# Graph attention layer with normalisation, residual and a per-node arithmetic network

A Trainium2 kernel in raw Bass, and a series of changes to it. Each change is traced through the code, then its result is given.

`project` normalises node rows and multiplies them by the weights, `prepare` builds tables of window bases and softmax shifts, and a branch on the graph picks `attend_any` or `attend_windows`. In `attend_windows` the edges run in groups of seven tiles through four slots: gathers fill `gathered`, the vector engine builds `member` and the messages, the tensor engine transposes `member`, looks up `edge_dst` and sums messages per node, and the scalar engine takes exponentials and evacuates PSUM. PSUM banks 0 to 3 hold the sums, 4 and 5 `member_t`, 6 `coef` and `node_no`, 7 `edge_dst`. Each engine walks the groups in its own order, and counting semaphores such as `d["member"]`, `d["memberT"]`, `d["edge_dst"]` and `d["msg"]` order the engines. `finish` then normalises the sums, adds the residual and runs the small network in chunks of four node tiles.

## The inputs

The reference program's inputs, by name, type and shape:

~~~text
x: float32 [6250, 512]
src: int32 [100000]
dst: int32 [100000]
edge_attr_8: float32 [100000, 8]
L0_gnn_W: float32 [512, 512]
L0_gnn_b: float32 [512]
L0_gnn_w_att_src: float32 [8, 64]
L0_gnn_w_att_dst: float32 [8, 64]
L0_ffn_Wa: float32 [3, 160, 160]
L0_ffn_ba: float32 [3, 160]
L0_ffn_Ws: float32 [3, 160, 160]
L0_ffn_bs: float32 [3, 160]
~~~

## The kernel

This version passes the check below. Parts that the changes do not touch are left out, as marked.

~~~python
from contextlib import ExitStack
import concourse.bass as bass
import numpy as np
from concourse import mybir
F32 = mybir.dt.float32
I32 = mybir.dt.int32
BF16 = mybir.dt.bfloat16
ALU = mybir.AluOpType
ACT = mybir.ActivationFunctionType
AX = mybir.AxisListType.X
P = 128
N, D, HEADS, E = 6250, 512, 8, 100000
HD = D // HEADS
SLOPE = 0.2
EPS = 1e-5
NODE_TILES = -(-N // P)
NODES = NODE_TILES * P
ROWS = NODES + P
NOWHERE = NODES
DC = D // P
HALF = D // 2 + HEADS // 2
ROW = 2 * HALF
GROUP = 7
CARRY_ROW = 32
GROUP_EDGES = P * GROUP - 1
GROUPS = -(-E // GROUP_EDGES)
EDGE_TILES = GROUPS * GROUP
TINY = 1e-30
FAR = 1 << 20
LOWEST = -3e38
SAFE_WIDTH = 64.0
RMAX = bass.bass_isa.ReduceOp.max
GE = 160
REM = GE - P
RESULT, CARRY_OUT = 100, 101
NIB_A, NIB_B, OP_ADD_IN, OP_SUB_IN = 0, 1, 35, 36
X_OP_ADD, X_OP_SUB = 105, 106
OPS_AT = 16
PAIRS = OPS_AT + 18
COMBOS = [(0, 0), (0, 1), (1, 0), (1, 1)]
OUTS = 6
CHUNK = 4
CHUNKS = NODE_TILES // CHUNK
# ... lines 44 to 47 left out
def rows_heads(rows):
    return rows.rearrange("p k (a w) -> p k a w", a=2)[:, :, :, D // 2:HALF]
def by_half(heads):
    return heads.rearrange("p (a h) -> p a h", a=2)
def tiles_by_half(heads):
    return heads.rearrange("p k (a h) -> p k a h", a=2)
# ... lines 54 to 63 left out
def reused(turn, slots=2):
    return not (isinstance(turn, int) and turn < slots)
def dma_count(turn, slot, slots=2):
    if isinstance(turn, int):
        return 16 * ((turn - slot) // slots + 1)
# ... lines 69 to 86 left out
def project(nc, top, banks, t, keep):
    with ExitStack() as ctx:
        def sb(name, shape, dt=F32):
            return ctx.enter_context(nc.sbuf_tensor(name, shape, dt))
        def sem(name):
            return top.enter_context(nc.semaphore(name))
# ... lines 93 to 131 left out
        CONSTS = 6 * 16
        last = NODE_TILES - 1
        with nc.Block() as block:
            @block.sync
            def _(sp):
# ... lines 137 to 144 left out
                load(1, 1)
                sp.dma_start(keep["ident"][:, :], t["ident"]).then_inc(s_const, 16)
                sp.dma_start(wt[:, :, :], t["wt"].rearrange("(c p) n -> p c n", p=P)).then_inc(s_const, 16)
                sp.dma_start(bias3[:, :], t["bias3"]).then_inc(s_const, 16)
# ... lines 149 to 170 left out
            def _(pool):
                nc.gpsimd.memset(zeros[:, :], 0.0).then_inc(s_zero, 1)
                nc.gpsimd.memset(ones3[:, :], 1.0).then_inc(s_set, 1)
                pool.wait_ge(s_const, CONSTS)
                for n, s in turns(pool, NODE_TILES):
                    pool.wait_ge(s_row, n + 1)
                    if reused(n):
                        pool.wait_ge(s_edst, n - 1)
                    nc.gpsimd.tensor_tensor(wide(prod_dst[:, s, :]), row_values(hrow[:, s, :]), wide(w_dst[:, :]),
                                            ALU.mult).then_inc(s_pdst, 1)
# ... lines 181 to 235 left out
            def _(pe):
                def gemm(n, s):
                    pe.wait_ge(s_xnT, n + 1)
                    if reused(n):
                        pe.wait_ge(s_row, n - 1)
                    nc.tensor.matmul(ps_h[s][:, :], ones3[:, :], bias_sum[2][:, :], start=True, stop=False)
                    for c in range(DC):
                        mm = nc.tensor.matmul(ps_h[s][:, :], xnT[:, s, c * P:(c + 1) * P], wt[:, c, :],
                                              start=False, stop=(c == DC - 1))
                    mm.then_inc(s_h, 1)
                def transpose(n, s):
                    pe.wait_ge(s_xn, n + 1)
                    if reused(n):
                        pe.wait_ge(s_xnT, n - 1)
                    for c in range(DC):
                        tr = nc.tensor.transpose(ps_t[s][:, c * P:(c + 1) * P], xn[:, s, c * P:(c + 1) * P],
                                                 keep["ident"][:, :])
                    tr.then_inc(s_tr, 1)
                pe.wait_ge(s_const, CONSTS)
                pe.wait_ge(s_set, 1)
                pe.wait_ge(s_bias, 3)
                for n, s in turns(pe, NODE_TILES):
                    transpose(n, s)
                    if reused(n, 1):
                        gemm(n - 1, 1 - s)
                gemm(last, 0)
            @block.scalar
            def _(act):
                def leaky(n, s):
                    act.wait_ge(s_h, n + 1)
                    if reused(n):
                        act.wait_ge(s_row, n - 1)
                    nc.scalar.activation(leak[:, s, :], ps_h[s][:, :], ACT.Copy, scale=SLOPE).then_inc(s_leak, 1)
                def sqrt(n, s):
                    act.wait_ge(s_ve, n + 1)
                    if reused(n):
                        act.wait_ge(s_rstd, n - 1)
                    nc.scalar.activation(std[:, s, :], var_eps[:, s, :], ACT.Sqrt).then_inc(s_std, 1)
                def keep_src(n, s):
                    act.wait_ge(s_esrc, n + 1)
                    nc.scalar.activation(by_half(keep["esrc"][:, bass.ds(n * HEADS, HEADS)]),
                                         row_heads(hrow[:, s, :]), ACT.Copy).then_inc(s_kept, 1)
                sqrt(0, 0)
                for n, s in turns(act, NODE_TILES):
                    act.wait_ge(s_tr, n + 1)
                    if reused(n):
                        act.wait_ge(s_h, n - 1)
                    nc.scalar.activation(xnT[:, s, :], ps_t[s][:, :], ACT.Copy).then_inc(s_xnT, 1)
                    if not (isinstance(n, int) and n == last):
                        sqrt(n + 1, 1 - s)
                    if reused(n):
                        keep_src(n - 2, s)
                    if reused(n, 1):
                        leaky(n - 1, 1 - s)
                leaky(last, 0)
                keep_src(last - 1, 1)
                keep_src(last, 0)
def attend_any(nc, top, banks, t, keep, branch_semaphores):
    with ExitStack() as ctx:
        def sb(name, shape, dt=F32):
            return ctx.enter_context(nc.sbuf_tensor(name, shape, dt))
        def sem(name):
            branch_semaphores.append(top.enter_context(nc.semaphore(name)))
            return branch_semaphores[-1]
# ... lines 300 to 340 left out
        with nc.Block() as block:
            @block.sync
            def _(sp):
                sp.dma_start(before[:, :], t["before"]).then_inc(s_load, 16)
            @block.gpsimd
            def _(pool):
                def gather(out, table, idx, semaphore):
                    pool.indirect_dma_start(out=out[:, :], out_offset=None, in_=table[:, :],
                                            in_offset=bass.IndirectOffsetOnAxis(ap=idx[:, :], axis=0)
                                            ).then_inc(semaphore, 16)
                def scatter(table, row, semaphore):
                    pool.indirect_dma_start(out=table[:, :],
                                            out_offset=bass.IndirectOffsetOnAxis(ap=put_idx[:, :], axis=0),
                                            in_=row[:, :], in_offset=None, bounds_check=ROWS - 1,
                                            oob_is_err=False).then_inc(semaphore, 16)
                for n in edge_turns(pool):
                    wait_alone(pool, s_src, n + 1, s_pool_on)
                    gather(grow, t["h"], src_idx, s_g)
                    wait_alone(pool, s_dst, n + 1, s_pool_on)
                    gather(arow, t["agg"], dst_idx, s_a)
                    gather(mrow, t["maxima"], dst_idx, s_m)
                    pool.wait_ge(s_put, n + 1)
                    wait_alone(pool, done["anew"], 2 * (n + 1), s_pool_on)
                    scatter(t["agg"], anew, s_ap)
                    scatter(t["maxima"], mnew, s_mp)
                    pool.wait_ge(s_ap, 16 * (n + 1))
                    pool.wait_ge(s_mp, 16 * (n + 1))
            @block.vector
            def _(dve):
# ... lines 370 to 372 left out
                for n in edge_turns(dve):
# ... lines 374 to 382 left out
                    dve.wait_ge(s_dc, n + 1)
                    nc.vector.tensor_copy(dst_wide[:, :], dcol[:, 0:1].to_broadcast([P, P])
                                          ).then_inc(done["dst_wide"], 1)
                    dve.wait_ge(done["dstT"], n + 1)
                    step("same", nc.vector.tensor_scalar(same[:, :], wide_t[:, 0:P], dcol[:, 0:1], None,
                                                         ALU.is_equal))
                    nc.vector.tensor_scalar(penalty[:, :], same[:, :], -1.0, -LOWEST, ALU.add,
                                            ALU.mult).then_inc(done["penalty"], 1)
# ... lines 391 to 396 left out
                    dve.wait_ge(s_m, 16 * (n + 1))
                    step("score", nc.vector.tensor_tensor(by_half(score[:, :]), row_heads(grow[:, :]),
                                                          by_half(mrow[:, HEADS:2 * HEADS]), ALU.add))
                    step("e", nc.vector.scalar_tensor_tensor(e[:, :], score[:, :], SLOPE, score[:, :], ALU.mult,
                                                             ALU.max))
                    nc.vector.tensor_copy(e_wide[:, :, :], e[:, :].unsqueeze(2).to_broadcast([P, HEADS, P])
                                          ).then_inc(done["e_wide"], 1)
                    dve.wait_ge(done["eT"], n + 1)
                    dve.wait_ge(done["penalty"], n + 1)
                    half = HEADS // 2
                    for b in range(2):
                        last = nc.vector.tensor_tensor(
                            masked[:, b * half:(b + 1) * half, :],
                            e_t[b][:, :].rearrange("p (h c) -> p h c", h=half),
                            penalty[:, :].unsqueeze(1).to_broadcast([P, half, P]), ALU.add)
                        if b == 0:
                            last.then_inc(done["masked"], 1)
# ... lines 414 to 425 left out
                    dve.wait_ge(done["exps"], n + 1)
                    step("coef", nc.vector.tensor_tensor(
                        coef[:, :], exps[:, HEADS:2 * HEADS],
                        dist[:, bass.ds(n, 1), :].rearrange("p o h -> p (o h)"), ALU.mult))
                    nc.vector.tensor_tensor(wide(msg[:, :]), row_values(grow[:, :]), over_values(coef[:, :]), ALU.mult
                                            ).then_inc(done["msg"], 1)
                    dve.wait_ge(s_a, 16 * (n + 1))
                    nc.vector.tensor_tensor(row_values(arow[:, :]), row_values(arow[:, :]),
# ... lines 434 to 436 left out
                    dve.wait_ge(s_scaled, 2 * (n + 1))
                    dve.wait_ge(done["sums"], n + 1)
                    nc.vector.tensor_tensor(row_values(anew[:, :]), row_values(arow[:, :]), wide(sums[:, :]), ALU.add
                                            ).then_inc(done["anew"], 1)
                    nc.vector.tensor_tensor(row_heads(anew[:, :]), row_heads(arow[:, :]),
                                            by_half(weights[:, 0:HEADS]), ALU.add).then_inc(done["anew"], 1)
            @block.scalar
            def _(act):
                for n in edge_turns(act):
                    act.wait_ge(done["diffs"], 2 * (n + 1))
                    nc.scalar.activation(exps[:, :], diffs[:, :], ACT.Exp).then_inc(done["exps"], 1)
            @block.tensor
            def _(pe):
                for n in edge_turns(pe):
                    pe.wait_ge(done["dst_wide"], n + 1)
                    nc.tensor.transpose(wide_t[:, 0:P], dst_wide[:, :], keep["ident"][:, :]
                                        ).then_inc(done["dstT"], 1)
                    pe.wait_ge(done["e_wide"], n + 1)
                    for h in range(HEADS):
                        k = h % (HEADS // 2)
                        last = nc.tensor.transpose(e_t[h // (HEADS // 2)][:, k * P:(k + 1) * P], e_wide[:, h, :],
                                                   keep["ident"][:, :])
                    last.then_inc(done["eT"], 1)
                    pe.wait_ge(done["msg"], n + 1)
                    nc.tensor.matmul(sums[:, :], same[:, :], msg[:, :], start=True, stop=True)
                    nc.tensor.matmul(weights[:, 0:HEADS], same[:, :], exps[:, HEADS:2 * HEADS], start=True,
                                     stop=True).then_inc(done["sums"], 1)
def prepare(nc, top, banks, t, keep):
    with ExitStack() as ctx:
        def sb(name, shape, dt=F32):
            return ctx.enter_context(nc.sbuf_tensor(name, shape, dt))
        def sem(name):
            return top.enter_context(nc.semaphore(name))
# ... lines 470 to 484 left out
        s_bases = sem("bases_spread")
        names = "base dstf rel_max esrc_max negated steps base_int excess far shift ed_copies zero_rows".split()
        d = {k: sem("prep_" + k) for k in names}
        s_chain = sem("prep_chain")
# ... lines 489 to 492 left out
        with nc.Block() as block:
            @block.sync
            def _(sp):
                sp.wait_ge(d["ed_copies"], 2)
                sp.wait_ge(d["zero_rows"], 3)
                sp.dma_start(t["maxima"].rearrange("(n p) c -> p n c", p=P), maxima[:, :, :]).then_inc(s_tab, 16)
                sp.wait_ge(parts["lo"], 1)
                sp.dma_start(t["shifts"].rearrange("(n p) c -> p n c", p=P),
                             shifts3[:, :, :, :].rearrange("p n q c -> p n (q c)")).then_inc(s_tab, 16)
                sp.wait_ge(s_tab, 32)
            @block.gpsimd
            def _(pool):
                pool.wait_ge(d["base"], 1)
                nc.gpsimd.partition_broadcast(keep["bases"][:, :], base_row[:, :]).then_inc(s_bases, 1)
                pool.wait_ge(d["rel_max"], 1)
                pool.wait_ge(d["esrc_max"], 1)
                pool.wait_ge(d["negated"], 2)
                nc.gpsimd.partition_all_reduce(reach[:, :], spread[:, :], P, RMAX).then_inc(s_all, 1)
            @block.vector
            def _(dve):
# ... lines 513 to 531 left out
                dve.wait_ge(d["dstf"], 1)
                step(nc.vector.tensor_tensor(rel, rel, keep["bases"][:, :].unsqueeze(2)
                                                    .to_broadcast(group_dst), ALU.subtract))
                step(nc.vector.memset(rel[CARRY_ROW:CARRY_ROW + 1, :, 0], 0.0))
                nc.vector.tensor_reduce(spread[:, 0:GROUPS], rel, AX, ALU.max).then_inc(d["rel_max"], 1)
# ... lines 537 to 545 left out
                step(nc.vector.tensor_tensor(
                    raised[:, :, :], edst, reach[:, G2:G2 + HEADS].unsqueeze(1)
                    .to_broadcast([P, NODE_TILES, HEADS]), ALU.add))
                nc.vector.scalar_tensor_tensor(shifts[:, 0:NODE_TILES, HEADS:], raised[:, :, :], SLOPE,
                                               raised[:, :, :], ALU.mult, ALU.max).then_inc(d["shift"], 1)
# ... lines 551 to 553 left out
                split3(nc.vector, dve.wait_ge, parts, shifts[:, :, :], shifts3[:, :, 0, :], shifts3[:, :, 1, :],
                       shifts3[:, :, 2, :], shifts_rest[:, :, :])
                step(nc.vector.tensor_tensor(width[:, :], reach[:, G2:G2 + HEADS],
                                                      reach[:, G2 + HEADS:], ALU.add))
                measures = (over[:, :], reach[:, 0:GROUPS], reach[:, GROUPS:G2], width[:, :])
                for i, measure in enumerate(measures):
                    nc.vector.tensor_reduce(excess[:, i:i + 1], measure, AX, ALU.max).then_inc(d["excess"], 1)
                dve.wait_ge(d["excess"], len(measures))
                for i, limit in enumerate((0.0, float(P - 1), 0.0, SAFE_WIDTH)):
                    nc.vector.tensor_scalar(keep["excess"][:, i:i + 1], excess[:, i:i + 1], limit, None, ALU.is_gt
                                            ).then_inc(d["far"], 1)
                dve.wait_ge(d["far"], len(measures))
                step(nc.vector.tensor_reduce(keep["general"][:, :], keep["excess"][:, :], AX, ALU.max))
def attend_windows(nc, top, psum, t, keep, branch_semaphores):
    with ExitStack() as ctx:
        def sb(name, shape, dt=F32):
            return ctx.enter_context(nc.sbuf_tensor(name, shape, dt))
        def sem(name):
            return branch_semaphores.pop() if branch_semaphores else top.enter_context(nc.semaphore(name))
        S = 4
        PARTS = 6 * HEADS
        gathered = sb("gathered", [P, S, GROUP, ROW])
        member = sb("member", [P, S, GROUP, P])
        memberT = sb("memberT", [P, S, GROUP, P], BF16)
        window = sb("window", [P, S, PARTS], BF16)
        at_dst = sb("at_dst", [P, GROUP, 2 * HEADS])
        score = sb("w_score", [P, GROUP, HEADS])
        leaky = sb("w_leaky", [P, GROUP, HEADS])
        diff = sb("w_diff", [P, S, GROUP, HEADS])
        summed = sb("summed", [P, S, ROW])
        node_sb = sb("node_no", [P, P])
        member_t = psum[:, 4:6, :].rearrange("p b c -> p (b c)")
        coef = psum[:, 6, 0:GROUP * HEADS]
        node_no = psum[:, 6, GROUP * HEADS:GROUP * HEADS + P]
        s_no, s_no_kept = sem("node_no_loaded"), sem("node_no_kept")
        s_pool_on = sem("w_pool_went_on")
        s_g = [sem(f"w_gathered{i}") for i in range(S)]
        s_put = [sem(f"w_stored{i}") for i in range(S)]
        s_carry = sem("w_carry_put")
        s_win = [sem(f"w_window_loaded{i}") for i in range(S)]
        names = ("member member_t memberT edge_dst at_dst score leaky diff ex coef msg sums evac").split()
        d = {k: sem("w_" + k) for k in names}
        def filled(g, per):
            return per * (g // S + 1)
        def sums_of(slot):
            return psum[:, 2 * (slot % 2):2 * (slot % 2) + 2, 0:HALF]
        def edge_dst(slot):
            return psum[:, 7, 0:GROUP * PARTS]
        def rounds(lead, drain):
            for u in range(-lead, GROUPS + drain):
                yield u, u % S
        def stage(u, slot, lag, do):
            if not 0 <= u - lag < GROUPS:
                return
            do(u - lag, (slot - lag) % S)
        def old(g, slots=S):
            return g >= slots
        with nc.Block() as block:
            @block.sync
            def _(sp):
                sp.dma_start(node_sb[:, :], t["node_no"]).then_inc(s_no, 16)
                def base_of(g):
                    return sp.value_load(keep["bases_int"][0:1, g:g + 1], min_val=0, max_val=NODES)
                def load_window(g, s):
                    base = base_of(g)
                    if old(g):
                        sp.wait_ge(d["edge_dst"], g - S + 1)
                    sp.dma_start(window[:, s, :], t["shifts"][bass.ds(base, P), :]).then_inc(s_win[s], 16)
                def store(g, s):
                    base = base_of(g)
                    if old(g, 1):
                        before = (s - 1) % S
                        sp.wait_ge(s_put[before], filled(g - 1, 16))
                    sp.wait_ge(d["evac"], g + 1)
                    sp.dma_start(t["agg"][bass.ds(base, P), :], summed[:, s, :]).then_inc(s_put[s], 16)
                def carry_in(g, s):
                    to = gathered[CARRY_ROW:CARRY_ROW + 1, s, 0, :]
                    if not old(g, 1):
                        sp.wait_ge(d["msg"], 1)
                        sp.dma_start(to, t["h"][NODES:NODES + 1, :]).then_inc(s_carry, 16)
                        return
                    base = base_of(g)
                    before = (s - 1) % S
                    sp.wait_ge(s_put[before], filled(g - 1, 16))
                    sp.wait_ge(d["msg"], g * GROUP + 1)
                    sp.dma_start(to, t["agg"][bass.ds(base, 1), :]).then_inc(s_carry, 16)
                for u, slot in rounds(2, 1):
                    stage(u, slot, -2, load_window)
                    stage(u, slot, 1, store)
                    stage(u, slot, 0, carry_in)
                for g in range(GROUPS - S, GROUPS):
                    sp.wait_ge(s_put[g % S], filled(g, 16))
            @block.gpsimd
            def _(pool):
                for g in range(GROUPS):
                    s = g % S
                    if old(g):
                        wait_alone(pool, d["sums"], g - S + 1, s_pool_on)
                    for j in range(GROUP):
                        pool.indirect_dma_start(
                            out=gathered[:, s, j, :], out_offset=None, in_=t["h"][:, :],
                            in_offset=bass.IndirectOffsetOnAxis(ap=keep["src"][:, g, j:j + 1], axis=0)
                        ).then_inc(s_g[s], 16)
            @block.vector
            def _(dve):
                def make_member(g, s):
                    if old(g):
                        dve.wait_ge(d["sums"], g - S + 1)
                    nc.vector.tensor_tensor(
                        member[:, s, :, :], node_no.unsqueeze(1).to_broadcast([P, GROUP, P]),
                        keep["rel"][:, g * GROUP:(g + 1) * GROUP].unsqueeze(2).to_broadcast([P, GROUP, P]),
                        ALU.is_equal).then_inc(d["member"], 1)
                def scores(g, s):
                    dve.wait_ge(d["edge_dst"], g + 1)
                    nc.vector.tensor_reduce(
                        at_dst[:, :, :], edge_dst(s).rearrange("p (j q c) -> p j c q", j=GROUP, q=3), AX, ALU.add
                    ).then_inc(d["at_dst"], 1)
                    dve.wait_ge(d["at_dst"], g + 1)
                    dve.wait_ge(s_g[s], filled(g, 16 * GROUP))
                    nc.vector.tensor_tensor(tiles_by_half(score[:, :, :]), rows_heads(gathered[:, s, :, :]),
                                            tiles_by_half(at_dst[:, :, 0:HEADS]), ALU.add).then_inc(d["score"], 1)
                    dve.wait_ge(d["score"], g + 1)
                    nc.vector.scalar_tensor_tensor(leaky[:, :, :], score[:, :, :], SLOPE, score[:, :, :], ALU.mult,
                                                   ALU.max).then_inc(d["leaky"], 1)
                    dve.wait_ge(d["leaky"], g + 1)
                    if old(g):
                        dve.wait_ge(d["ex"], g - S + 1)
                    nc.vector.tensor_tensor(diff[:, s, :, :], leaky[:, :, :], at_dst[:, :, HEADS:], ALU.subtract
                                            ).then_inc(d["diff"], 1)
                def messages(g, s):
                    dve.wait_ge(d["ex"], g + 1)
                    nc.vector.tensor_tensor(
                        tiles_by_half(coef.rearrange("p (j h) -> p j h", j=GROUP)), rows_heads(gathered[:, s, :, :]),
                        tiles_by_half(keep["dist"][:, g * GROUP:(g + 1) * GROUP, :]), ALU.mult
                    ).then_inc(d["coef"], 1)
                    dve.wait_ge(d["coef"], g + 1)
                    for j in range(GROUP):
                        values = row_values(gathered[:, s, j, :])
                        nc.vector.tensor_tensor(
                            values, values, by_half(coef[:, j * HEADS:(j + 1) * HEADS]).unsqueeze(3)
                            .to_broadcast([P, 2, HEADS // 2, HD]), ALU.mult).then_inc(d["msg"], 1)
                dve.wait_ge(s_no, 16)
                nc.vector.tensor_copy(node_no, node_sb[:, :]).then_inc(s_no_kept, 1)
                dve.wait_ge(s_no_kept, 1)
                for u, slot in rounds(1, 0):
                    stage(u, slot, 0, scores)
                    stage(u, slot, -1, make_member)
                    stage(u, slot, 0, messages)
            @block.tensor
            def _(pe):
                def transpose(g, s):
                    pe.wait_ge(d["member"], g + 1)
                    if old(g, 1):
                        pe.wait_ge(d["memberT"], g)
                    for j in range(GROUP):
                        last = nc.tensor.transpose(member_t[:, j * P:(j + 1) * P], member[:, s, j, :],
                                                   keep["ident"][:, :])
                    last.then_inc(d["member_t"], 1)
                def at_edges(g, s):
                    pe.wait_ge(d["memberT"], g + 1)
                    pe.wait_ge(s_win[s], filled(g, 16))
                    if old(g, 1):
                        pe.wait_ge(d["at_dst"], g)
                    for j in range(GROUP):
                        last = nc.tensor.matmul(edge_dst(s)[:, j * PARTS:(j + 1) * PARTS], memberT[:, s, j, :],
                                                window[:, s, :], start=True, stop=True)
                    last.then_inc(d["edge_dst"], 1)
                def add_tile(g, s, j, start, stop):
                    for a in range(2):
                        last = nc.tensor.matmul(sums_of(s)[:, a, :], member[:, s, j, :],
                                                gathered[:, s, j, a * HALF:(a + 1) * HALF], start=start, stop=stop)
                    return last
                def add_first(g, s):
                    pe.wait_ge(d["member"], g + 1)
                    if old(g, 2):
                        pe.wait_ge(d["evac"], g - 1)
                    for j in range(1, 5):
                        pe.wait_ge(d["msg"], g * GROUP + j + 1)
                        add_tile(g, s, j, j == 1, False)
                def add_rest(g, s):
                    for j in range(5, GROUP):
                        pe.wait_ge(d["msg"], g * GROUP + j + 1)
                        add_tile(g, s, j, False, False)
                    pe.wait_ge(s_carry, 16 * (g + 1))
                    add_tile(g, s, 0, False, True).then_inc(d["sums"], 1)
                for u, slot in rounds(1, 0):
                    stage(u, slot, -1, transpose)
                    stage(u, slot, 0, add_first)
                    stage(u, slot, -1, at_edges)
                    stage(u, slot, 0, add_rest)
            @block.scalar
            def _(act):
                def copy(out, in_):
                    return nc.scalar.activation(out, in_, ACT.Copy)
                def exps(g, s):
                    act.wait_ge(d["diff"], g + 1)
                    nc.scalar.activation(rows_heads(gathered[:, s, :, :]), tiles_by_half(diff[:, s, :, :]), ACT.Exp
                                         ).then_inc(d["ex"], 1)
                def turn_member(g, s):
                    act.wait_ge(d["member_t"], g + 1)
                    if old(g):
                        act.wait_ge(d["edge_dst"], g - S + 1)
                    copy(memberT[:, s, :, :], member_t[:, 0:GROUP * P].rearrange("p (j c) -> p j c", j=GROUP)
                         ).then_inc(d["memberT"], 1)
                def evacuate(g, s):
                    act.wait_ge(d["sums"], g + 1)
                    if old(g):
                        act.wait_ge(s_put[s], filled(g - S, 16))
                    copy(summed[:, s, :].rearrange("p (a w) -> p a w", a=2), sums_of(s)).then_inc(d["evac"], 1)
                for u, slot in rounds(1, 1):
                    stage(u, slot, 0, exps)
                    stage(u, slot, 1, evacuate)
                    stage(u, slot, -1, turn_member)
def finish(nc, top, banks, t, keep):
    with ExitStack() as ctx:
        def sb(name, shape, dt=F32):
            return ctx.enter_context(nc.sbuf_tensor(name, shape, dt))
        def sem(name):
            return top.enter_context(nc.semaphore(name))
        C = CHUNK
        w1 = sb("w1", [PAIRS, 5, P])
        w1_part = [sb(f"w1_part{i}", [PAIRS, 5, P], BF16) for i in range(3)]
        w1_rest = sb("w1_rest", [PAIRS, 5, P])
        w1_sum = [sb(f"w1_sum{i}", [PAIRS, 5, P], BF16) for i in range(3)]
        w1_pick = sb("w1_pick", [PAIRS, 3])
        w2 = sb("w2", [P, 13, P])
        w3 = sb("w3", [P, 5, 8])
        b2 = sb("b2", [P, 5])
        b3 = sb("b3", [P, 8])
        countdown = sb("countdown", [P, 64])
        digits = sb("digits", [P, 2, 16])
        x = sb("x_in", [P, 2, C, D])
        agg = sb("agg_in", [P, 2, C, ROW])
        y = sb("y", [P, 2, C, D])
# ... lines 788 to 799 left out
        ops_rest = sb("ops_rest", [P, C, 2])
        ident16 = sb("fident16", [P, P], BF16)
        flags = sb("flags", [P, C, 3])
        both = sb("both", [P, 2, C, 2])
# ... lines 804 to 826 left out
        parts = {k: sem("w1_" + k) for k in ("hi", "rest", "mid", "lo")}
        s_w1, s_i16 = sem("w1_split"), sem("fin_ident16_set")
        per_chunk = ("wsum rsum x1 var_eps std rstd res best first ops_hi ops_rest ops_mid ops_rest2 ops_lo "
                     "feats_nibbles flags both m_add all "
                     "m_sub active active2 feats_t featsT mm h1 h2 y3 v3 added subbed value clipped shifted "
                     "rounded carry carried").split()
        per_tile = "scaled stats mean_var y hits hot placed".split()
        d = {k: sem("fin_" + k) for k in per_chunk + per_tile}
        def chunks(eng):
# ... lines 836 to 841 left out
        LAST = NODE_TILES - CHUNKS * C
# ... lines 843 to 845 left out
        with nc.Block() as block:
            @block.sync
            def _(sp):
                for name, tile in (("w1", w1), ("w1_pick", w1_pick), ("w2", w2), ("w3", w3), ("b2", b2), ("b3", b3),
                                   ("countdown", countdown), ("digits", digits)):
                    whole = tile[:, :, :] if len(tile.shape) == 3 else tile[:, :]
                    sp.dma_start(whole, t[name]).then_inc(s_w, 16)
                def load(c, s, k):
                    if reused(c):
                        wait_alone(sp, d["res"], c - 1, s_sp_on)
                    rows = bass.ds(c * (C * P), k * P)
                    sp.dma_start(x[:, s, 0:k, :], t["x"][rows, :].rearrange("(k p) n -> p k n", p=P)
                                 ).then_inc(s_in[s], 16)
                    sp.dma_start(agg[:, s, 0:k, :], t["agg"][rows, :].rearrange("(k p) n -> p k n", p=P)
                                 ).then_inc(s_in[s], 16)
                def store(c, s, k):
                    wait_alone(sp, d["placed"], c * C + k, s_sp_on)
                    wait_alone(sp, d["carried"], c + 1, s_sp_on)
                    if k == C:
                        sp.dma_start(t["out"][bass.ds(c * (C * P), C * P), :].rearrange("(k p) n -> p k n", p=P),
                                     res[:, s, :, :]).then_inc(s_out[s], 16)
                    else:
                        rows = N - CHUNKS * C * P
                        sp.dma_start(t["out"][N - rows:N, :], res[0:rows, s, 0, :]).then_inc(s_out[s], 16)
                for c, s, k in chunks(sp):
                    load(c, s, k)
                    if reused(c, 3):
                        store(c - 3, 1 - s, C)
                store(CHUNKS - 2, 0, C)
                store(CHUNKS - 1, 1, C)
                store(CHUNKS, 0, NODE_TILES - CHUNKS * C)
                sp.wait_ge(s_out[0], dma_count(CHUNKS, 0))
                sp.wait_ge(s_out[1], dma_count(CHUNKS - 1, 1))
            @block.gpsimd
            def _(pool):
                def choose(c, s, k):
                    def need(name):
                        pool.wait_ge(d[name], c + 1)
                    need("flags")
                    mark, add, sub = (flags[:, 0:k, i] for i in range(3))
                    nc.gpsimd.tensor_tensor(picks[:, s, 0:k, 0], mark, add, ALU.mult).then_inc(d["m_add"], 1)
                    nc.gpsimd.tensor_tensor(both[:, s, 0:k, 0], mark, sub, ALU.mult).then_inc(d["both"], 1)
                    need("both")
                    nc.gpsimd.tensor_tensor(both[:, s, 0:k, 1], both[:, s, 0:k, 0], add, ALU.mult
                                            ).then_inc(d["all"], 1)
                    need("all")
                    nc.gpsimd.tensor_tensor(picks[:, s, 0:k, 1], both[:, s, 0:k, 0], both[:, s, 0:k, 1],
                                            ALU.subtract).then_inc(d["m_sub"], 1)
                    need("m_sub")
                    need("m_add")
                    nc.gpsimd.tensor_tensor(active[:, s, 0:k], picks[:, s, 0:k, 0], picks[:, s, 0:k, 1], ALU.add
                                            ).then_inc(d["active"], 1)
                    need("active")
                    nc.gpsimd.tensor_tensor(active2[:, s, 0:k], active[:, s, 0:k], active[:, s, 0:k], ALU.add).then_inc(d["active2"], 1)
                for c, s, k in chunks(pool):
                    pool.wait_ge(d["y"], c * C + k)
                    if reused(c):
                        pool.wait_ge(s_out[s], dma_count(c - 2, s))
                    nc.gpsimd.tensor_tensor(res[:, s, 0:k, :], x[:, s, 0:k, :], y[:, s, 0:k, :], ALU.add
                                            ).then_inc(d["res"], 1)
                    choose(c, s, k)
            @block.scalar
            def _(act):
                def sqrt(c, k):
                    act.wait_ge(d["var_eps"], c + 1)
                    nc.scalar.activation(std[:, 0:k], var_eps[:, 0:k], ACT.Sqrt).then_inc(d["std"], 1)
                def features(c, k):
                    w = k * P
                    act.wait_ge(d["feats_t"], c + 1)
                    if reused(c, 1):
                        act.wait_ge(d["mm"], 10 * (c - 1) + 5)
                    nc.scalar.activation(featsT[:, 0:w], feats_t[0:PAIRS, 0:w], ACT.Copy).then_inc(d["featsT"], 1)
                def relu1(c, k):
                    w = k * P
                    for i, g in enumerate(ORDER1):
                        act.wait_ge(d["mm"], 10 * c + i + 1)
                        nc.scalar.activation(h1[:, g, 0:w], layer[g][:, 0:w], ACT.Relu).then_inc(d["h1"], 1)
                def relu2(c, k, groups):
                    w = k * P
                    for g in groups:
                        act.wait_ge(d["mm"], 10 * c + 5 + g + 1)
                        if reused(c, 1):
                            act.wait_ge(d["y3"], c)
                        nc.scalar.activation(h2[:, g, 0:w], layer[(5 + g) % 6][:, 0:w], ACT.Relu,
                                             bias=b2[:, g:g + 1]).then_inc(d["h2"], 1)
                act.wait_ge(s_w, 8 * 16)
                nc.scalar.activation(ident16[:, :], keep["ident"][:, :], ACT.Copy).then_inc(s_i16, 1)
                sqrt(0, C)
                features(0, C)
                for c, s, k in chunks(act):
                    relu1(c, k)
                    if not is_last(c):
# ... lines 938 to 944 left out
                    relu2(c, k, (3, 4))
            @block.tensor
            def _(pe):
                def transpose(c, s, k):
                    for name in ("ops_hi", "ops_mid", "ops_lo"):
                        pe.wait_ge(d[name], c + 1)
                    if reused(c, 1):
                        pe.wait_ge(d["featsT"], c)
                    wait_alone(pe, d["feats_nibbles"], c + 1, s_pe_on)
                    for j in range(k):
                        last = nc.tensor.transpose(feats_t[0:PAIRS, j * P:(j + 1) * P], feats[:, s, j, :],
                                                   ident16[:, :])
                    last.then_inc(d["feats_t"], 1)
                def layer1(c, k):
                    w = k * P
                    pe.wait_ge(d["featsT"], c + 1)
                    for g in ORDER1:
                        if reused(c, 1) and g < 4:
                            pe.wait_ge(d["h2"], 5 * (c - 1) + g + 2)
                        nc.tensor.matmul(layer[g][:, 0:w], w1_sum[2][:, g, :], featsT[:, 0:w], start=True,
                                         stop=True).then_inc(d["mm"], 1)
                def layer2(c, k, groups):
# ... lines 967 to 990 left out
                pe.wait_ge(s_ones, 2)
                pe.wait_ge(s_i16, 1)
                pe.wait_ge(s_w1, 3)
                transpose(0, 0, C)
# ... lines 995 to 1010 left out
            def _(dve):
# ... lines 1012 to 1087 left out
                def tail(c, s, k):
# ... lines 1089 to 1117 left out
                    for j in range(k):
                        nc.vector.tensor_tensor(hot[:, j, :, :], digits[:, :, :],
                                                rounded[:, j, 0:2].unsqueeze(2).to_broadcast([P, 2, 16]),
                                                ALU.is_equal).then_inc(d["hot"], 1)
                    nc.vector.scalar_tensor_tensor(carry[:, 0:k], rounded[:, 0:k, 2], 0.5, active[:, s, 0:k],
                                                   ALU.is_gt, ALU.mult).then_inc(d["carry"], 1)
# ... lines 1124 to 1152 left out
ROUNDER = 1.5 * 2.0 ** 23
SHAPES = {
# ... lines 1155 to 1159 left out
def program(nc, t):
    with ExitStack() as top:
        def sb(name, shape, dt=F32):
            return top.enter_context(nc.sbuf_tensor("k_" + name, shape, dt))
        keep = {
# ... lines 1165 to 1172 left out
            "ident": top.enter_context(nc.sbuf_tensor("ident", [P, P], F32)),
            "esrc": top.enter_context(nc.sbuf_tensor("esrc", [P, NODE_TILES * HEADS], F32)),
            "edst": top.enter_context(nc.sbuf_tensor("edst", [P, NODE_TILES * HEADS], F32)),
        }
        psum = top.enter_context(nc.psum_tensor("bank", [P, 8, 512], F32))
        banks = [psum[:, i, :] for i in range(8)]
        t["h"] = nc.dram_tensor("table_h", (ROWS, ROW), F32).ap()
        t["agg"] = nc.dram_tensor("table_agg", (ROWS, ROW), F32).ap()
        t["maxima"] = nc.dram_tensor("table_maxima", (ROWS, 2 * HEADS), F32).ap()
        t["shifts"] = nc.dram_tensor("table_shifts", (ROWS, 6 * HEADS), BF16).ap()
# ... lines 1183 to 1188 left out
        with nc.Else():
            attend_windows(nc, top, psum, t, keep, branch_semaphores)
        finish(nc, top, banks, t, keep)
def layout(x, src, dst, edge_attr_8, L0_gnn_W, L0_gnn_b, L0_gnn_w_att_src, L0_gnn_w_att_dst,
# ... lines 1193 to 1247 left out
    a["countdown"] = np.broadcast_to(np.tile(16.0 - np.arange(16), 4).astype(np.float32), (P, 64))
    a["digits"] = np.broadcast_to(np.arange(16).astype(np.float32), (P, 2, 16))
    return a
def kernel(**inputs):
# ... lines 1252 to 1257 left out
    for name, shape in SHAPES.items():
        assert arrays["in_" + name].shape == shape, name
        dt = mybir.dt.from_np(arrays["in_" + name].dtype)
        t[name] = nc.dram_tensor("in_" + name, shape, dt, kind="ExternalInput").ap()
    t["out"] = nc.dram_tensor("out", (N, D), F32, kind="ExternalOutput").ap()
# ... lines 1263 to 1265 left out
~~~

## The check

Each version is built for the chip and then run in the instruction-level simulator with its race detector on. The run must end, and the outputs must be finite and agree with the reference within bounds. A version can fail by a data race (a PSUM bank conflict among them), a semaphore race, a deadlock, NaN or inf, wrong values, a read of memory that it has not written, or a refusal by the build. The simulator fills memory that was never written with NaN and refuses most reads of bytes that still belong to an earlier tile.

## Change 1, to the kernel above

~~~diff
--- before.py
+++ after.py
@@ -583,8 +583,8 @@
         summed = sb("summed", [P, S, ROW])
         node_sb = sb("node_no", [P, P])
         member_t = psum[:, 4:6, :].rearrange("p b c -> p (b c)")
-        coef = psum[:, 6, 0:GROUP * HEADS]
-        node_no = psum[:, 6, GROUP * HEADS:GROUP * HEADS + P]
+        coef = psum[:, 6, GROUP * PARTS:GROUP * PARTS + GROUP * HEADS]
+        node_no = psum[:, 7, GROUP * PARTS:GROUP * PARTS + P]
         s_no, s_no_kept = sem("node_no_loaded"), sem("node_no_kept")
         s_pool_on = sem("w_pool_went_on")
         s_g = [sem(f"w_gathered{i}") for i in range(S)]
@@ -598,7 +598,7 @@
         def sums_of(slot):
             return psum[:, 2 * (slot % 2):2 * (slot % 2) + 2, 0:HALF]
         def edge_dst(slot):
-            return psum[:, 7, 0:GROUP * PARTS]
+            return psum[:, 6 + slot % 2, 0:GROUP * PARTS]
         def rounds(lead, drain):
             for u in range(-lead, GROUPS + drain):
                 yield u, u % S
@@ -712,8 +712,8 @@
                 def at_edges(g, s):
                     pe.wait_ge(d["memberT"], g + 1)
                     pe.wait_ge(s_win[s], filled(g, 16))
-                    if old(g, 1):
-                        pe.wait_ge(d["at_dst"], g)
+                    if old(g, 2):
+                        pe.wait_ge(d["at_dst"], g - 1)
                     for j in range(GROUP):
                         last = nc.tensor.matmul(edge_dst(s)[:, j * PARTS:(j + 1) * PARTS], memberT[:, s, j, :],
                                                 window[:, s, :], start=True, stop=True)
~~~

The change alternates `edge_dst` between PSUM banks 6 and 7, moves `coef` and `node_no` behind it in those banks, and makes `at_edges` wait for `at_dst` one group further back. Two things are to be checked: whether `at_edges` never writes a bank while the vector engine accesses `coef` or `node_no` there, and whether each `edge_dst` bank has been read by `scores` before its next overwrite.

`coef` now holds columns 336 to 391 of bank 6, and `edge_dst` is bank `6 + slot % 2`, so `at_edges(2)` writes bank 6. On the tensor queue it follows `add_first(1)`, whose last wait, `pe.wait_ge(d["msg"], g * GROUP + j + 1)` with g = 1 and j = 4, asks for 12. `messages(1)` makes increments 8 to 14, and its multiplies for j = 5 and 6 still read `coef`. The other waits need `memberT` 3, the window and `at_dst` 1. `memberT` 3 leads back to `make_member(2)`, which the vector queue runs before `messages(1)`. Nothing orders those two multiplies before the matmuls. The Trainium skill's PSUM page forbids two engines in one bank and quadrant at once, disjoint columns included.

`node_no` is safe: `make_member(g)` ends before `at_edges(g)`, and `make_member(g + 1)` follows `scores(g)`. Bank reuse holds too: `at_edges(g)` overwrites the bank of group g - 2 and waits for `at_dst` g - 1, the reduce of `scores(g - 2)`. The data race is on `coef`, in bank 6.

Verdict: it fails with a data race.

Result: the version failed with a data race.

~~~text
PsumBankConflict: PSUM bank conflict (core 0): PE WRITE(bank) and the earlier DVE READ(bank) both use PSUM bank 6, partitions 0-31, and nothing orders them: the earlier instruction is DVE instruction #512 and engine PE is only synchronized with DVE instructions through #510. Two engines may not access one 2048-byte PSUM bank within the same 32-partition quadrant at the same time, reads included and whether or not their bytes overlap (here partitions 0-127 on DVE and 0-127 on PE): the bank is one single-ported RAM per partition and the hardware does not arbitrate. On trn2 the NEFF runs to completion and NRT reports TRAINIUM_NC_ERROR_TYPE_PSUM_COLLISION (NRT_EXEC_COMPLETED_WITH_ERR, code 1004), a colliding read can return corrupted data and a colliding Activation or DVE write is mostly dropped; measured for every pairing of a PE write, an Activation read or write and a DVE read or write in one block, clean across quadrants and across banks. Order the two with a semaphore wait, or put them on different banks. (neuron-cc's scheduler fences such pairs, in a pass concourse does not run; Tile serializes the accesses to each PSUM bank.)
[cut]
~~~

## Change 2, to the kernel above

~~~diff
--- before.py
+++ after.py
@@ -572,7 +572,9 @@
             return branch_semaphores.pop() if branch_semaphores else top.enter_context(nc.semaphore(name))
         S = 4
         PARTS = 6 * HEADS
+        ident16 = sb("ident16", [P, P], BF16)
         gathered = sb("gathered", [P, S, GROUP, ROW])
+        member16 = sb("member16", [P, S, GROUP, P], BF16)
         member = sb("member", [P, S, GROUP, P])
         memberT = sb("memberT", [P, S, GROUP, P], BF16)
         window = sb("window", [P, S, PARTS], BF16)
@@ -582,23 +584,24 @@
         diff = sb("w_diff", [P, S, GROUP, HEADS])
         summed = sb("summed", [P, S, ROW])
         node_sb = sb("node_no", [P, P])
-        member_t = psum[:, 4:6, :].rearrange("p b c -> p (b c)")
-        coef = psum[:, 6, 0:GROUP * HEADS]
-        node_no = psum[:, 6, GROUP * HEADS:GROUP * HEADS + P]
+        member_t = psum[:, 4, :].bitcast(BF16)
+        coef = psum[:, 5, 0:GROUP * HEADS]
+        node_no = psum[:, 5, GROUP * HEADS:GROUP * HEADS + P]
         s_no, s_no_kept = sem("node_no_loaded"), sem("node_no_kept")
         s_pool_on = sem("w_pool_went_on")
+        s_i16 = sem("ident16_set")
         s_g = [sem(f"w_gathered{i}") for i in range(S)]
         s_put = [sem(f"w_stored{i}") for i in range(S)]
         s_carry = sem("w_carry_put")
         s_win = [sem(f"w_window_loaded{i}") for i in range(S)]
-        names = ("member member_t memberT edge_dst at_dst score leaky diff ex coef msg sums evac").split()
+        names = ("member16 member member_t memberT edge_dst at_dst score leaky diff ex coef msg sums evac").split()
         d = {k: sem("w_" + k) for k in names}
         def filled(g, per):
             return per * (g // S + 1)
         def sums_of(slot):
             return psum[:, 2 * (slot % 2):2 * (slot % 2) + 2, 0:HALF]
         def edge_dst(slot):
-            return psum[:, 7, 0:GROUP * PARTS]
+            return psum[:, 6 + slot % 2, 0:GROUP * PARTS]
         def rounds(lead, drain):
             for u in range(-lead, GROUPS + drain):
                 yield u, u % S
@@ -706,14 +709,14 @@
                     if old(g, 1):
                         pe.wait_ge(d["memberT"], g)
                     for j in range(GROUP):
-                        last = nc.tensor.transpose(member_t[:, j * P:(j + 1) * P], member[:, s, j, :],
-                                                   keep["ident"][:, :])
+                        last = nc.tensor.transpose(member_t[:, j * P:(j + 1) * P], member16[:, s, j, :],
+                                                   ident16[:, :])
                     last.then_inc(d["member_t"], 1)
                 def at_edges(g, s):
                     pe.wait_ge(d["memberT"], g + 1)
                     pe.wait_ge(s_win[s], filled(g, 16))
-                    if old(g, 1):
-                        pe.wait_ge(d["at_dst"], g)
+                    if old(g, 2):
+                        pe.wait_ge(d["at_dst"], g - 1)
                     for j in range(GROUP):
                         last = nc.tensor.matmul(edge_dst(s)[:, j * PARTS:(j + 1) * PARTS], memberT[:, s, j, :],
                                                 window[:, s, :], start=True, stop=True)
@@ -749,6 +752,11 @@
                     act.wait_ge(d["diff"], g + 1)
                     nc.scalar.activation(rows_heads(gathered[:, s, :, :]), tiles_by_half(diff[:, s, :, :]), ACT.Exp
                                          ).then_inc(d["ex"], 1)
+                def widen_member(g, s):
+                    act.wait_ge(d["member16"], g + 1)
+                    if old(g):
+                        act.wait_ge(d["sums"], g - S + 1)
+                    copy(member[:, s, :, :], member16[:, s, :, :]).then_inc(d["member"], 1)
                 def turn_member(g, s):
                     act.wait_ge(d["member_t"], g + 1)
                     if old(g):
~~~

The change makes `transpose` read `member16` and `ident16` into a BF16 `member_t`, defines `widen_member`, alternates `edge_dst` between two banks, and moves `coef` and `node_no` to bank 5. Two things are to be checked: whether the `at_dst` wait in `at_edges` protects each `edge_dst` bank until `scores` has read it, and whether `member16` and `ident16` are written before `transpose` reads them.

`edge_dst` is bank 6 for even slots and bank 7 for odd ones, so `at_edges(g)` overwrites what group g - 2 left. Its wait is `pe.wait_ge(d["at_dst"], g - 1)`, and increment g - 1 comes from the reduce in `scores(g - 2)`. `coef` and `node_no` sit in bank 5, which only the vector engine touches. This place holds.

`ident16` is created by `sb("ident16", [P, P], BF16)` and is then named at one place only, as the identity of `nc.tensor.transpose`. No copy, DMA or memset writes it, and `s_i16` is neither incremented nor waited on. `make_member` still writes `member`, the F32 tensor, and increments `d["member"]`, so `transpose(0)` is released and reads `ident16`. The tensor's bytes come from SBUF that earlier functions' closed `ExitStack`s gave back, so the read finds another tile's leftovers or nothing.

`member16` is a second fault: no line writes it, and `widen_member` merely reads it and is never staged. The same first `transpose` call takes both operands.

Verdict: it reads memory that it has not written, or goes out of bounds.

Result: the version read memory that it had not written, or went out of bounds.

~~~text
RuntimeError: Attempt to read data for sbuf tensor ident16 (id: 81) accessed memory that's potentially conflicting with
  - wt (line 90, 
~~~

## Change 3, to the kernel above

~~~diff
--- before.py
+++ after.py
@@ -583,8 +583,8 @@
         summed = sb("summed", [P, S, ROW])
         node_sb = sb("node_no", [P, P])
         member_t = psum[:, 4:6, :].rearrange("p b c -> p (b c)")
-        coef = psum[:, 6, 0:GROUP * HEADS]
-        node_no = psum[:, 6, GROUP * HEADS:GROUP * HEADS + P]
+        coef = psum[:, 6, GROUP * PARTS:GROUP * PARTS + GROUP * HEADS]
+        node_no = psum[:, 7, GROUP * PARTS:GROUP * PARTS + P]
         s_no, s_no_kept = sem("node_no_loaded"), sem("node_no_kept")
         s_pool_on = sem("w_pool_went_on")
         s_g = [sem(f"w_gathered{i}") for i in range(S)]
~~~

The change moves `coef` to later columns of PSUM bank 6 and `node_no` into bank 7, behind the columns of `edge_dst`. Two things are to be checked: whether the columns of `edge_dst` and `node_no` are disjoint and fit within bank 7, and whether the matmuls of `at_edges` never write bank 7 while `make_member` reads `node_no` there.

`GROUP * PARTS` is 7 * 48 = 336. `edge_dst` takes columns 0 to 335 of bank 7 and `node_no` columns 336 to 463, out of 512 FP32 columns. `coef` takes 336 to 391 of bank 6, where only the vector engine works. The matmuls use `start=True`, but the Trainium skill's PSUM page says that this clears the written-bits of the bank and leaves unwritten bytes as they are. The columns are disjoint, and `node_no` keeps its values.

`at_edges(g)` waits for `memberT` g + 1. That increment is made by `turn_member(g)`, which waits for `transpose(g)`, which waits for `member` g + 1. So `make_member(g)` has finished reading `node_no`. The vector queue reaches `make_member(g + 1)` only after `scores(g)`, whose first line waits for `edge_dst` g + 1. The seventh matmul carries that increment, and matmuls complete in program order.

The reads of `scores` are fenced by `pe.wait_ge(d["at_dst"], g)`. Vector and tensor engines therefore take turns in bank 7.

Verdict: it passes the check.

Result: the version passed the check.

## Change 4, on top of change 3

~~~diff
--- before.py
+++ after.py
@@ -712,8 +712,8 @@
                 def at_edges(g, s):
                     pe.wait_ge(d["memberT"], g + 1)
                     pe.wait_ge(s_win[s], filled(g, 16))
-                    if old(g, 1):
-                        pe.wait_ge(d["at_dst"], g)
+                    if old(g, 2):
+                        pe.wait_ge(d["at_dst"], g - 1)
                     for j in range(GROUP):
                         last = nc.tensor.matmul(edge_dst(s)[:, j * PARTS:(j + 1) * PARTS], memberT[:, s, j, :],
                                                 window[:, s, :], start=True, stop=True)
~~~

The change makes `at_edges` wait for `at_dst` one group further back, while `edge_dst` stays in the single PSUM bank 7. Two things are to be checked: whether `scores` has finished reading `edge_dst` for one group before `at_edges` overwrites it for the next, and whether `make_member` is never reading `node_no` in bank 7 while those matmuls write.

`at_edges(g)` writes bank 7 every time, so it needs the reduce of `scores(g - 1)` to be over, which is `at_dst` at g. The explicit wait now asks for g - 1 only, and for g = 1 there is none. Another chain remains. In `scores(g - 1)` the vector queue itself stops at `dve.wait_ge(d["at_dst"], g + 1)`, here with value g, directly after the reduce. Only later does it run `make_member(g)`, which makes `member` g + 1. `transpose(g)` waits for that, `turn_member(g)` waits for `transpose(g)`, and `at_edges(g)` begins with `pe.wait_ge(d["memberT"], g + 1)`. The reduce is complete before the overwrite, for g = 1 as well.

`make_member(g)` reads `node_no` in bank 7 and stands inside that same chain, so it too has ended when `at_edges(g)` starts. `make_member(g + 1)` stands behind `scores(g)`, which waits for `edge_dst` g + 1 from the seventh and last matmul. No read of `node_no` overlaps these writes, and both places hold.

Verdict: it passes the check.

Result: the version passed the check.

## Change 5, on top of change 4

~~~diff
--- before.py
+++ after.py
@@ -572,7 +572,9 @@
             return branch_semaphores.pop() if branch_semaphores else top.enter_context(nc.semaphore(name))
         S = 4
         PARTS = 6 * HEADS
+        ident16 = sb("ident16", [P, P], BF16)
         gathered = sb("gathered", [P, S, GROUP, ROW])
+        member16 = sb("member16", [P, S, GROUP, P], BF16)
         member = sb("member", [P, S, GROUP, P])
         memberT = sb("memberT", [P, S, GROUP, P], BF16)
         window = sb("window", [P, S, PARTS], BF16)
@@ -582,23 +584,24 @@
         diff = sb("w_diff", [P, S, GROUP, HEADS])
         summed = sb("summed", [P, S, ROW])
         node_sb = sb("node_no", [P, P])
-        member_t = psum[:, 4:6, :].rearrange("p b c -> p (b c)")
-        coef = psum[:, 6, GROUP * PARTS:GROUP * PARTS + GROUP * HEADS]
-        node_no = psum[:, 7, GROUP * PARTS:GROUP * PARTS + P]
+        member_t = psum[:, 4, :].bitcast(BF16)
+        coef = psum[:, 5, 0:GROUP * HEADS]
+        node_no = psum[:, 5, GROUP * HEADS:GROUP * HEADS + P]
         s_no, s_no_kept = sem("node_no_loaded"), sem("node_no_kept")
         s_pool_on = sem("w_pool_went_on")
+        s_i16 = sem("ident16_set")
         s_g = [sem(f"w_gathered{i}") for i in range(S)]
         s_put = [sem(f"w_stored{i}") for i in range(S)]
         s_carry = sem("w_carry_put")
         s_win = [sem(f"w_window_loaded{i}") for i in range(S)]
-        names = ("member member_t memberT edge_dst at_dst score leaky diff ex coef msg sums evac").split()
+        names = ("member16 member member_t memberT edge_dst at_dst score leaky diff ex coef msg sums evac").split()
         d = {k: sem("w_" + k) for k in names}
         def filled(g, per):
             return per * (g // S + 1)
         def sums_of(slot):
             return psum[:, 2 * (slot % 2):2 * (slot % 2) + 2, 0:HALF]
         def edge_dst(slot):
-            return psum[:, 7, 0:GROUP * PARTS]
+            return psum[:, 6 + slot % 2, 0:GROUP * PARTS]
         def rounds(lead, drain):
             for u in range(-lead, GROUPS + drain):
                 yield u, u % S
@@ -658,11 +661,12 @@
             def _(dve):
                 def make_member(g, s):
                     if old(g):
-                        dve.wait_ge(d["sums"], g - S + 1)
+                        dve.wait_ge(d["member_t"], g - S + 1)
+                        dve.wait_ge(d["member"], g - S + 1)
                     nc.vector.tensor_tensor(
-                        member[:, s, :, :], node_no.unsqueeze(1).to_broadcast([P, GROUP, P]),
+                        member16[:, s, :, :], node_no.unsqueeze(1).to_broadcast([P, GROUP, P]),
                         keep["rel"][:, g * GROUP:(g + 1) * GROUP].unsqueeze(2).to_broadcast([P, GROUP, P]),
-                        ALU.is_equal).then_inc(d["member"], 1)
+                        ALU.is_equal).then_inc(d["member16"], 1)
                 def scores(g, s):
                     dve.wait_ge(d["edge_dst"], g + 1)
                     nc.vector.tensor_reduce(
@@ -702,12 +706,12 @@
             @block.tensor
             def _(pe):
                 def transpose(g, s):
-                    pe.wait_ge(d["member"], g + 1)
+                    pe.wait_ge(d["member16"], g + 1)
                     if old(g, 1):
                         pe.wait_ge(d["memberT"], g)
                     for j in range(GROUP):
-                        last = nc.tensor.transpose(member_t[:, j * P:(j + 1) * P], member[:, s, j, :],
-                                                   keep["ident"][:, :])
+                        last = nc.tensor.transpose(member_t[:, j * P:(j + 1) * P], member16[:, s, j, :],
+                                                   ident16[:, :])
                     last.then_inc(d["member_t"], 1)
                 def at_edges(g, s):
                     pe.wait_ge(d["memberT"], g + 1)
@@ -736,6 +740,7 @@
                         add_tile(g, s, j, False, False)
                     pe.wait_ge(s_carry, 16 * (g + 1))
                     add_tile(g, s, 0, False, True).then_inc(d["sums"], 1)
+                pe.wait_ge(s_i16, 1)
                 for u, slot in rounds(1, 0):
                     stage(u, slot, -1, transpose)
                     stage(u, slot, 0, add_first)
@@ -749,6 +754,11 @@
                     act.wait_ge(d["diff"], g + 1)
                     nc.scalar.activation(rows_heads(gathered[:, s, :, :]), tiles_by_half(diff[:, s, :, :]), ACT.Exp
                                          ).then_inc(d["ex"], 1)
+                def widen_member(g, s):
+                    act.wait_ge(d["member16"], g + 1)
+                    if old(g):
+                        act.wait_ge(d["sums"], g - S + 1)
+                    copy(member[:, s, :, :], member16[:, s, :, :]).then_inc(d["member"], 1)
                 def turn_member(g, s):
                     act.wait_ge(d["member_t"], g + 1)
                     if old(g):
@@ -760,9 +770,11 @@
                     if old(g):
                         act.wait_ge(s_put[s], filled(g - S, 16))
                     copy(summed[:, s, :].rearrange("p (a w) -> p a w", a=2), sums_of(s)).then_inc(d["evac"], 1)
+                copy(ident16[:, :], keep["ident"][:, :]).then_inc(s_i16, 1)
                 for u, slot in rounds(1, 1):
                     stage(u, slot, 0, exps)
                     stage(u, slot, 1, evacuate)
+                    stage(u, slot, -1, widen_member)
                     stage(u, slot, -1, turn_member)
 def finish(nc, top, banks, t, keep):
     with ExitStack() as ctx:
~~~

The change builds membership in BF16 `member16`, transposes it with `ident16`, widens it into `member` on the scalar engine, alternates `edge_dst` between two banks, and moves `coef` and `node_no` to bank 5. Two things are to be checked: whether `ident16` is complete before the first `transpose` reads it, and whether `make_member` rewrites a `member16` slot only after `transpose` and `widen_member` have read it.

The scalar queue starts with `copy(ident16[:, :], keep["ident"][:, :]).then_inc(s_i16, 1)`, ahead of its rounds. The tensor queue runs `pe.wait_ge(s_i16, 1)` before its first round, and `transpose(0)` comes after it. The increment is attached to the copy and fires on its completion, so `ident16` is whole at every read.

`make_member(g)` with g of 4 or more rewrites the `member16` slot of group g - 4. It waits for `member_t` g - 3, carried by the seventh transpose of group g - 4, and matmuls complete in program order. It also waits for `member` g - 3, which `widen_member(g - 4)` makes once its copy is done. Both readers are finished.

The other moved buffers hold as well. `widen_member(g)` waits for `sums` g - 3 before it overwrites `member`. `member_t` needs 896 of the 1024 BF16 columns of bank 4. Bank 5, with `coef` and `node_no`, is touched by the vector engine alone. `edge_dst` returns to a bank two groups later, after `at_dst` g - 1.

Verdict: it passes the check.

Result: the version passed the check.

## Change 6, on top of change 4

~~~diff
--- before.py
+++ after.py
@@ -572,7 +572,9 @@
             return branch_semaphores.pop() if branch_semaphores else top.enter_context(nc.semaphore(name))
         S = 4
         PARTS = 6 * HEADS
+        ident16 = sb("ident16", [P, P], BF16)
         gathered = sb("gathered", [P, S, GROUP, ROW])
+        member16 = sb("member16", [P, S, GROUP, P], BF16)
         member = sb("member", [P, S, GROUP, P])
         memberT = sb("memberT", [P, S, GROUP, P], BF16)
         window = sb("window", [P, S, PARTS], BF16)
@@ -582,23 +584,24 @@
         diff = sb("w_diff", [P, S, GROUP, HEADS])
         summed = sb("summed", [P, S, ROW])
         node_sb = sb("node_no", [P, P])
-        member_t = psum[:, 4:6, :].rearrange("p b c -> p (b c)")
-        coef = psum[:, 6, GROUP * PARTS:GROUP * PARTS + GROUP * HEADS]
-        node_no = psum[:, 7, GROUP * PARTS:GROUP * PARTS + P]
+        member_t = psum[:, 4, :].bitcast(BF16)
+        coef = psum[:, 5, 0:GROUP * HEADS]
+        node_no = psum[:, 5, GROUP * HEADS:GROUP * HEADS + P]
         s_no, s_no_kept = sem("node_no_loaded"), sem("node_no_kept")
         s_pool_on = sem("w_pool_went_on")
+        s_i16 = sem("ident16_set")
         s_g = [sem(f"w_gathered{i}") for i in range(S)]
         s_put = [sem(f"w_stored{i}") for i in range(S)]
         s_carry = sem("w_carry_put")
         s_win = [sem(f"w_window_loaded{i}") for i in range(S)]
-        names = ("member member_t memberT edge_dst at_dst score leaky diff ex coef msg sums evac").split()
+        names = ("member16 member member_t memberT edge_dst at_dst score leaky diff ex coef msg sums evac").split()
         d = {k: sem("w_" + k) for k in names}
         def filled(g, per):
             return per * (g // S + 1)
         def sums_of(slot):
             return psum[:, 2 * (slot % 2):2 * (slot % 2) + 2, 0:HALF]
         def edge_dst(slot):
-            return psum[:, 7, 0:GROUP * PARTS]
+            return psum[:, 6 + slot % 2, 0:GROUP * PARTS]
         def rounds(lead, drain):
             for u in range(-lead, GROUPS + drain):
                 yield u, u % S
@@ -658,11 +661,12 @@
             def _(dve):
                 def make_member(g, s):
                     if old(g):
-                        dve.wait_ge(d["sums"], g - S + 1)
+                        dve.wait_ge(d["member_t"], g - S + 1)
+                        dve.wait_ge(d["member"], g - S + 1)
                     nc.vector.tensor_tensor(
-                        member[:, s, :, :], node_no.unsqueeze(1).to_broadcast([P, GROUP, P]),
+                        member16[:, s, :, :], node_no.unsqueeze(1).to_broadcast([P, GROUP, P]),
                         keep["rel"][:, g * GROUP:(g + 1) * GROUP].unsqueeze(2).to_broadcast([P, GROUP, P]),
-                        ALU.is_equal).then_inc(d["member"], 1)
+                        ALU.is_equal).then_inc(d["member16"], 1)
                 def scores(g, s):
                     dve.wait_ge(d["edge_dst"], g + 1)
                     nc.vector.tensor_reduce(
@@ -702,12 +706,12 @@
             @block.tensor
             def _(pe):
                 def transpose(g, s):
-                    pe.wait_ge(d["member"], g + 1)
+                    pe.wait_ge(d["member16"], g + 1)
                     if old(g, 1):
                         pe.wait_ge(d["memberT"], g)
                     for j in range(GROUP):
-                        last = nc.tensor.transpose(member_t[:, j * P:(j + 1) * P], member[:, s, j, :],
-                                                   keep["ident"][:, :])
+                        last = nc.tensor.transpose(member_t[:, j * P:(j + 1) * P], member16[:, s, j, :],
+                                                   ident16[:, :])
                     last.then_inc(d["member_t"], 1)
                 def at_edges(g, s):
                     pe.wait_ge(d["memberT"], g + 1)
@@ -749,6 +753,11 @@
                     act.wait_ge(d["diff"], g + 1)
                     nc.scalar.activation(rows_heads(gathered[:, s, :, :]), tiles_by_half(diff[:, s, :, :]), ACT.Exp
                                          ).then_inc(d["ex"], 1)
+                def widen_member(g, s):
+                    act.wait_ge(d["member16"], g + 1)
+                    if old(g):
+                        act.wait_ge(d["sums"], g - S + 1)
+                    copy(member[:, s, :, :], member16[:, s, :, :]).then_inc(d["member"], 1)
                 def turn_member(g, s):
                     act.wait_ge(d["member_t"], g + 1)
                     if old(g):
@@ -760,9 +769,11 @@
                     if old(g):
                         act.wait_ge(s_put[s], filled(g - S, 16))
                     copy(summed[:, s, :].rearrange("p (a w) -> p a w", a=2), sums_of(s)).then_inc(d["evac"], 1)
+                copy(ident16[:, :], keep["ident"][:, :]).then_inc(s_i16, 1)
                 for u, slot in rounds(1, 1):
                     stage(u, slot, 0, exps)
                     stage(u, slot, 1, evacuate)
+                    stage(u, slot, -1, widen_member)
                     stage(u, slot, -1, turn_member)
 def finish(nc, top, banks, t, keep):
     with ExitStack() as ctx:
~~~

The change builds membership in BF16 `member16`, transposes it with a scalar-engine copy `ident16`, widens it into `member`, alternates `edge_dst` between two banks, and moves `coef` and `node_no` to bank 5. Two things are to be checked: whether `make_member` rewrites a `member16` slot only after `transpose` and `widen_member` have read it, and whether `ident16` is complete before the first `transpose` reads it.

`make_member(g)` with g of 4 or more rewrites the `member16` slot of group g - 4. Its waits are `member_t` g - 3 and `member` g - 3. The first is carried by the last of seven transposes of group g - 4, and matmuls complete in program order. The second is made by `widen_member(g - 4)` when its copy is done. Both readers have finished, so this place holds.

`ident16` is written by the scalar engine in `copy(ident16[:, :], keep["ident"][:, :]).then_inc(s_i16, 1)`. No line waits for `s_i16`. On the tensor queue the first work is `transpose(0)`, whose only wait is `pe.wait_ge(d["member16"], g + 1)` with value 1, because `old(g, 1)` is false for group 0. That increment comes from `make_member(0)` on the vector engine, behind the load of `node_sb` and the copy into `node_no`. None of these steps waits for the scalar engine.

The engines run independently, so `transpose(0)` may read `ident16` before or during the copy. That unordered read is a data race.

Verdict: it fails with a data race.

Result: the version failed with a data race.

~~~text
RaceCondition: Single-core race (core 0)
READ(ident16) without proper synchronization with prior op WRITE(ident16) which is Activation instruction #197, but this READ is only synchronized with Activation instructions through #196.
Prior Instruction I-16119 : ACT Activation out=[dt.bfloat16@ident16_set:[[128, 128], [1, 128]]] in=[dt.float32@ident_set:[[128, 128], [1, 128]], 0, 1, 0] func=ActivationFunctionType.Copy  update:S[any_sums]++1
Current Instruction I-11419 :  PE Matmult wait:S[a_gathered]>=1 out=[dt.bfloat16@bank_set+4096:[[8192, 128], [1, 128]]] in=[dt.bfloat16@ident16_set:[[128, 128], [1, 128]], dt.bfloat16@member16_set:[[3584, 128], [1, 128]]] start_tensor_calc=True stop_tensor_calc=True is_transpose=True tile_size=(128, 128) tile_position=(0, 0) 
~~~
